# A change to a kernel

A Trainium2 kernel in raw Bass for eight cores. Each change is traced through the code before it is run; then its result is given, and at the end why.

## The inputs

From the reference program:

~~~python
kernel_name = 'mk_seq_preln_d1_jaxref_r4_9e2440'
~~~

The reference program's inputs, by name, type and shape, before any split over the cores:

~~~text
L0_attn_x: float32 [2, 1024, 512]
L0_attn_wq: float32 [512, 512]
L0_attn_wk: float32 [512, 128]
L0_attn_wv: float32 [512, 128]
L0_attn_wo: float32 [512, 512]
L0_ffn_gate_W_packed: int32 [4096, 256]
L0_ffn_gate_scales: float32 [4096, 16]
L0_ffn_up_W_packed: int32 [4096, 256]
L0_ffn_up_scales: float32 [4096, 16]
L0_ffn_down_W_packed: int32 [512, 2048]
L0_ffn_down_scales: float32 [512, 128]
~~~

## The kernel

This version passes the check below. Parts that the changes do not touch are left out, as marked.

~~~python
from contextlib import ExitStack
import concourse.bass as bass
import numpy as np
from concourse import mybir
F32 = mybir.dt.float32
F32R = mybir.dt.float32r
BF16 = mybir.dt.bfloat16
FP8 = mybir.dt.float8e5
I32 = mybir.dt.int32
U32 = mybir.dt.uint32
U8 = mybir.dt.uint8
ALU = mybir.AluOpType
ACT = mybir.ActivationFunctionType
AX_X = mybir.AxisListType.X
P = 128
CORES = 8
B, T, D = 2, 1024, 512
HEADS, KV_HEADS, HD = 16, 4, 32
REP = HEADS // KV_HEADS
KV = KV_HEADS * HD
MLP, QBLOCK = 4096, 32
DC = D // P
BANK = 512
EPS = 1e-5
MASKED = -1e30
GELU_C, GELU_A = 0.7978845608028654, 0.044715
SHARE = CORES // B
OWN = T // SHARE
OWN_TILES = OWN // P
KEY_TILES = T // P
TILES = OWN_TILES + KEY_TILES
STEP = P // SHARE
VW = 2 * HD + 2
ROPE_W = 2 * HD
GROUPS = QBLOCK // 2
WORDS = 3 * D
QUARTER = P // (D // QBLOCK)
CODE_SCALE = float(2 ** 14)
PADDED = P + 2
W_RING, W_EARLY, W_AHEAD, VALUES = 3, 2, 2, 3
def block_kernel(nc, x_own_in, x_keys_in, wq_in, wk_in, wv_in, wo_in, rope_in, mask_q_in, mask_k_in, codes_in,
                 gu_scales_in, dn_scales_in, out):
    with ExitStack() as ctx:
        def sem(name):
            return ctx.enter_context(nc.semaphore(name))
        def sems(prefix, names):
            return (sem(prefix + n) for n in names.split())
        def in_scope(scope):
            return lambda name, cols, dt=F32: scope.enter_context(nc.sbuf_tensor(name, [P, cols], dt))
        sb = in_scope(ctx)
# ... lines 51 to 55 left out
        stats = sb("stats", 2 * 6)
        mean_var = sb("mean_var", TILES * 2)
        neg_mean = sb("neg_mean", TILES)
        var_eps = sb("var_eps", TILES)
        rstd = sb("rstd", TILES)
# ... lines 61 to 63 left out
        max_parts = [sb(f"max_parts{r}", REP * 2, F32R) for r in range(4)]
        xn = [sb(f"xn{r}", D) for r in range(2)]
# ... lines 66 to 77 left out
        with ExitStack() as scope_ab:
            sb = in_scope(scope_ab)
            q_nat = [sb(f"q_nat{r}", D) for r in range(OWN_TILES)]
            v_parts = sb("v_parts", KV_HEADS * KEY_TILES * VW, F32R)
            k_stack = sb("k_stack", KV_HEADS * T, F32R)
            q_parts = [sb(f"q_parts{r}", 2 * REP * 4 * HD, F32R) for r in range(2)]
            q_stacks = [sb(f"q_stacks{n}", 2 * REP * P, F32R) for n in range(OWN_TILES * KV_HEADS // 2)]
# ... lines 85 to 92 left out
                rope = sb("rope", TILES * ROPE_W)
# ... lines 94 to 97 left out
            with ExitStack() as scope_b:
# ... lines 99 to 102 left out
                gu_hi = [sb(f"gu_hi{r}", 4 * D, F32R) for r in range(2)]
                gu_lo = [sb(f"gu_lo{r}", 4 * D, F32R) for r in range(2)]
                probs = [sb(f"probs{r}", BANK) for r in range(4)]
                probs_hi = [sb(f"probs_hi{r}", BANK, F32R) for r in range(4)]
                probs_lo = [sb(f"probs_lo{r}", BANK, F32R) for r in range(4)]
                out_t = [sb(f"out_t{r}", BANK) for r in range(2)]
                inv_sum = sb("inv_sum", REP)
                xt_hi, xt_lo = sb("xt_hi", DC * OWN, F32R), sb("xt_lo", DC * OWN, F32R)
        sb = in_scope(ctx)
# ... lines 112 to 116 left out
        psum = ctx.enter_context(nc.psum_tensor("psum", [P, 8 * BANK], F32))
        def bank(n, cols=BANK, at=0):
            return psum[:, n * BANK + at:n * BANK + at + cols]
        own_dma, rope_dma, mask_dma, wo_dma = sems("", "own_dma rope_dma mask_dma wo_dma")
# ... lines 121 to 124 left out
        dn_s_dma, out_dma = sems("", "dn_s_dma out_dma")
        w_hi_done, w_lo_done = ([sem(f"w_{part}_{n}_done") for n in ("kv", "q")] for part in ("hi", "lo"))
        pool_consts, wo_hi_done, wo_lo_done = sems("", "pool_consts wo_hi_done wo_lo_done")
        a_stats, a_mean, a_neg_mean, a_veps, a_rstd, a_xn, a_xt_ps, a_xt_hi, a_xt_lo, a_proj, a_v_hi, a_rope, \
            a_rotated, a_k_hi, a_k_parts, a_kt_ps, a_kt_sb = sems(
                "a_", "stats mean neg_mean veps rstd xn xt_ps xt_hi xt_lo proj v_hi rope "
                      "rotated k_hi k_parts kt_ps kt_sb")
        b_q_hi, b_q_parts, b_qt_ps, b_by_query, b_part_max, b_max, b_max_hi, b_max_parts, b_mt_ps, b_mt_sb, \
            b_by_key, b_exp, b_hi, b_hi_dve, b_lo_pool, b_lo_dve, b_pv, b_out_sb, b_out_ps, b_inv, b_joined, \
            b_scaled = sems("b_", "q_hi q_parts qt_ps by_query part_max max max_hi max_parts mt_ps mt_sb by_key exp hi "
                                  "hi_dve lo_pool lo_dve pv out_sb out_ps inv joined scaled")
        b_qt_sb = [sem(f"b_qt_sb{r}") for r in range(2)]
        c_at_ps, c_at_hi, c_at_lo, c_proj, c_x, c_stats, c_mean, c_veps, c_rstd, c_xn, c_xt_ps, c_xt_hi, c_xt_lo = sems(
            "c_", "at_ps at_hi at_lo proj x stats mean veps rstd xn xt_ps xt_hi xt_lo")
# ... lines 139 to 141 left out
        d_gate, d_up, d_square, d_inner, d_tanh, d_gelu, d_y, d_y_hi, d_y_lo, d_down, d_sum, d_out = sems(
            "d_", "gate up square inner tanh gelu y y_hi y_lo down sum out")
        def wait(eng, semaphore, value):
            if value > 0:
                eng.wait_ge(semaphore, value)
        def f32(ap):
            return ap.bitcast(F32)
        def heads_of(ap, n):
            return ap.rearrange("p (h d) -> p h d", h=n)
        def halves(ap, n):
            return ap.rearrange("p (h a d) -> p h a d", h=n, a=2)
        HALF, BEFORE_OWN = KEY_TILES // 2, 4
        tiles = [(False, n) for n in range(BEFORE_OWN)] + [(True, n) for n in range(OWN_TILES)] + [
            (False, n) for n in range(BEFORE_OWN, KEY_TILES)]
        def tile_at(i):
            return tiles[i] if 0 <= i < TILES else (None, None)
        def rows_of(own, n):
            return (x_own if own else x_keys)[:, n * D:(n + 1) * D]
        def rope_of(own, n):
            return (n if own else OWN_TILES + n) * ROPE_W
        def w_piece(buf, own):
            return buf[:, 0:DC * D] if own else buf[:, DC * D:DC * (D + 2 * KV)]
        def w_chunk(buf, own, c):
            cols = D if own else 2 * KV
            return w_piece(buf, own)[:, c * cols:(c + 1) * cols]
        def v_part(t, at, cols):
            return v_parts[:].rearrange("p (g t c) -> p g t c", g=KV_HEADS, c=VW)[:, :, t, at:at + cols]
        def queries_of(pair):
            qt, g = unit(2 * pair)
            return heads_of(q_nat[qt][:, g * P:(g + 2) * P], 2 * REP)
        UNITS = OWN_TILES * KV_HEADS
        A_XN, A_XT, A_HI, A_LO, A_PROJ, A_ROPE, A_ROT, A_V = 0, 1, 1, 1, 2, 3, 3, 3
        A_K_HI, A_K_LO, A_KT, A_KT_SB = 4, 4, 5, 6
        OWN_DONE = BEFORE_OWN + OWN_TILES + A_ROT
        Q_HI, Q_LO, Q_T, Q_SB = OWN_DONE, OWN_DONE, OWN_DONE, OWN_DONE + 1
        PAIRS = UNITS // 2
        KV_CHUNKS, Q_CHUNKS = ([(own, c) for c in range(DC)] for own in (False, True))
        W_HI_AT = {0: KV_CHUNKS, 3: Q_CHUNKS[:2], 4: Q_CHUNKS[2:]}
        W_LO_AT = {1: KV_CHUNKS, 4: Q_CHUNKS[:2], 5: Q_CHUNKS[2:]}
        SLOTS_A = range(max(TILES + A_KT_SB, Q_SB + PAIRS))
        def unit(u):
            return u // KV_HEADS, u % KV_HEADS
# ... lines 184 to 196 left out
        CHUNKS = len(chunks)
        FIRST = [min(j for j, (v, _) in enumerate(chunks) if v == u) for u in range(UNITS)]
        LAST = [max(j for j, (v, _) in enumerate(chunks) if v == u) for u in range(UNITS)]
        def chunk_cols(j):
            kb, skip, before = chunks[j][1][-1]
            return before + REP * (P - skip)
        pieces = [(u, h, c) for u in range(UNITS) for h in range(REP) for c in range(unit(u)[0] + 1)]
        LEAD_MAXIMA, LAG_PV, LAG_OUT_SB, LAG_OUT_PS, LAG_SCALED = 2, 3, 4, 5, 6
        RATES = (3, 1.143)
        piece_slot, at = [], FIRST[-1] - LEAD_MAXIMA - 2 + 1e-6
        for u, _, _ in reversed(pieces):
            piece_slot.insert(0, int(np.floor(at)))
            at -= 1 / RATES[unit(u)[0]]
        LEAD_B = -piece_slot[0]
        maxima_at = {FIRST[u] - LEAD_MAXIMA: u for u in range(UNITS)}
        C_AT, C_PROJ, C_X, C_XN, C_XT, C_LAST = 1, 3, 4, 5, 6, 7
        c_base = [LAST[(t + 1) * KV_HEADS - 1] + LAG_SCALED for t in range(OWN_TILES)]
        C_PARTS = [(range(KV_HEADS),), (range(KV_HEADS - 1), range(KV_HEADS - 1, KV_HEADS))]
        AHEAD = 4
        def c_parts(j, lag):
            return [(t, part) for t in range(OWN_TILES) for part in range(len(C_PARTS[t]))
                    if c_base[t] + lag - (AHEAD if part + 1 < len(C_PARTS[t]) else 0) == j]
        def part_count(t, part):
            return sum(len(C_PARTS[s]) for s in range(t)) + part + 1
        def part_columns(t, part):
            return C_PARTS[t][part][0] * P, len(C_PARTS[t][part]) * P
        SLOTS_B = range(-LEAD_B, c_base[-1] + C_LAST + 1)
        FIRST_B = TILES + A_PROJ - 1
        START_B = FIRST_B + LEAD_B
        SLOTS = range(START_B + SLOTS_B[-1] + 1)
        def pieces_at(j):
            return [n for n in range(len(pieces)) if piece_slot[n] == j]
        def last_piece(n):
            return n + 1 == len(pieces) or pieces[n + 1][0] != pieces[n][0]
        def maxima_of(u):
            return neg_part[u % 4][:].rearrange("p (h c) -> p h c", h=REP)
        def c_tile(j, lag):
            return c_base.index(j - lag) if j - lag in c_base else None
# ... lines 235 to 247 left out
        place_of, joined = {}, False
# ... lines 249 to 256 left out
        def item_place(kind, n, part):
            return place_of[kind, n] if (kind, n) in place_of else c_banks[kind][part]
        def item_bank(kind, n, part=0):
            return item_place(kind, n, part)[0]
        def wait_item_bank(eng, kind, n, part=0):
            eng.wait_ge(*item_place(kind, n, part)[1])
        def low_on_dve(j):
            return j % 4 == 3
        def high_on_dve(j):
            return j % 3 == 0 and j > 8
        def wait_high(eng, j):
            before = sum(high_on_dve(i) == high_on_dve(j) for i in range(j + 1))
            eng.wait_ge(b_hi_dve if high_on_dve(j) else b_hi, before)
        def wait_low(eng, j):
            if j >= 0:
                before = sum(low_on_dve(i) == low_on_dve(j) for i in range(j + 1))
                eng.wait_ge(b_lo_dve if low_on_dve(j) else b_lo_pool, before)
        PACK_AT = {-4: 0, -3: 1, c_base[-1] + C_AT: 2, c_base[-1] + C_PROJ: 3}
        UNPACK_AT = {6: 0, 18: 1, c_base[-1] + C_XT: 2}
        W_FULL_AT = {s: (n // 2, n % 2) for n, s in enumerate((16, 22, 28, 34))}
        W_HI_PART_AT = {s + 1: v for s, v in W_FULL_AT.items()}
        W_LO_PART_AT = {s + 2: v for s, v in W_FULL_AT.items()}
        WARM_START, WARM_NORM, WARM_SPLIT = 8, 30, 12
        WO_AT = 6
        def wo_chunk(buf, c):
            return buf[:, c * D:(c + 1) * D]
        def low_part(eng, j, done):
            n, r = chunk_cols(j), j % 4
            wait_high(eng, j)
            eng.tensor_tensor(probs_lo[r][:, 0:n], probs[r][:, 0:n], f32(probs_hi[r][:, 0:n]),
                              ALU.subtract).then_inc(done, 1)
        def value_columns(q, m):
            return values[q % VALUES][:, m * 2 * P:(m + 1) * 2 * P].bitcast(FP8)
        def scale_columns(src, m):
            return src[:, m * 2 * P:(m + 1) * 2 * P].unsqueeze(1).broadcast_to([P, 4, 2 * P])
        def weight_order(q, m):
            if m == 2:
                return 2 * W_EARLY + 3 * q - max(0, 2 * (q - (GROUPS - W_AHEAD)))
            return 2 * q + m if q < W_EARLY else 2 * W_EARLY + 3 * (q - W_AHEAD) + 1 + m
        def weight_slot(q, m):
            return w32[weight_order(q, m) % W_RING]
        def high_part(q, m):
            return dn_hi[q % 2][:] if m == 2 else gu_hi[q % 2][:, m * 2 * D:(m + 1) * 2 * D]
        def low_part_of(q, m):
            return dn_lo[q % 2][:] if m == 2 else gu_lo[q % 2][:, m * 2 * D:(m + 1) * 2 * D]
        def wait_part_free(eng, q, m):
            wait(eng, (d_gate, d_up, d_down)[m], q - 1)
        GATE, UP, UNPACKED, GU_SCALES, DN_SCALES = (0, 1), 2, 3, 4, 5
# ... lines 305 to 307 left out
            def load_keys(n):
                sp.dma_start(x_keys[:, n * D:(n + 1) * D], x_keys_in[n * P:(n + 1) * P, :]).then_inc(keys_dma[n], 16)
# ... lines 310 to 341 left out
        def _(pool):
            pool.memset(minus_half[:], -0.5).then_inc(pool_consts, 1)
            pool.memset(ident[:], 0.0).then_inc(pool_consts, 1)
            pool.memset(ident_bf[:], 0.0).then_inc(pool_consts, 1)
            for r in range(2):
                pool.memset(f32(k_parts[r][:].rearrange("p (g c) -> p g c", g=KV_HEADS)[:, :, 0:HD]), 0.0
                            ).then_inc(pool_consts, 1)
                pool.memset(f32(q_parts[r][:].rearrange("p (h c) -> p h c", h=2 * REP)[:, :, 0:HD]), 0.0
                            ).then_inc(pool_consts, 1)
            ones = v_parts[:].rearrange("p (b c) -> p b c", c=VW)
            pool.memset(f32(ones[:, :, 2 * HD:2 * HD + 1]), 1.0).then_inc(pool_consts, 1)
            pool.memset(f32(ones[:, :, 2 * HD + 1:VW]), 0.0).then_inc(pool_consts, 1)
            pool.wait_ge(pool_consts, 9)
            for r in range(2):
                pool.memset(f32(k_parts[r][:].rearrange("p (g c) -> p g c", g=KV_HEADS)[:, :, 0:2]), 1.0
                            ).then_inc(pool_consts, 1)
            for m in (ident[:], ident_bf[:]):
                pool.affine_select(out=m, in_=m, compare_op=ALU.not_equal, fill=1.0, base=0,
                                   pattern=[[-1, P]], channel_multiplier=1).then_inc(pool_consts, 1)
            pool.wait_ge(pool_consts, 13)
            pool.tensor_copy(ident_r[:], ident[:]).then_inc(pool_consts, 1)
            def inverse_deviation(n, mean_sem, veps_sem, rstd_sem):
                pool.wait_ge(mean_sem, n + 1)
                pool.tensor_scalar(var_eps[:, n:n + 1], mean_var[:, 2 * n + 1:2 * n + 2], EPS, None,
                                   ALU.add).then_inc(veps_sem, 1)
                pool.wait_ge(veps_sem, n + 1)
                pool.tensor_tensor(rstd[:, n:n + 1], var_eps[:, n:n + 1], minus_half[:],
                                   ALU.pow).then_inc(rstd_sem, 1)
# ... lines 370 to 399 left out
            def weight_low(q, m):
                pool.wait_ge(w_hi_part, weight_order(q, m) + 1)
                wait_part_free(pool, q, m)
                pool.tensor_tensor(low_part_of(q, m), weight_slot(q, m)[:], f32(high_part(q, m)),
                                   ALU.subtract).then_inc(w_lo_part, 1)
            def maximum_parts(n):
                u, _, c = pieces[n]
                maximum = maxima_of(u)[:, :, 0]
                if c > 0:
                    maximum = neg_max[u % 4][:]
                    pool.wait_ge(b_max, u - KV_HEADS + 1)
                else:
                    pool.wait_ge(b_part_max, n + 1)
                wait(pool, b_mt_ps, u - 3)
                both = max_parts[u % 4][:].rearrange("p (h s) -> p h s", h=REP)
                pool.tensor_copy(both[:, :, 0], maximum).then_inc(b_max_hi, 1)
                pool.wait_ge(b_max_hi, u + 1)
                pool.tensor_tensor(both[:, :, 1], maximum, f32(both[:, :, 0]), ALU.subtract).then_inc(b_max_parts, 1)
            def phase_b(j):
                if 0 <= (c := j - WO_AT - 1) < DC:
                    pool.wait_ge(wo_hi_done, c + 1)
                    pool.tensor_tensor(wo_chunk(wo_lo, c), wo_chunk(wo_raw, c), f32(wo_chunk(wo_hi, c)),
                                       ALU.subtract).then_inc(wo_lo_done, 1)
                if 0 <= j - 2 < CHUNKS and not low_on_dve(j - 2):
                    low_part(pool, j - 2, b_lo_pool)
                for n in pieces_at(j - 1):
                    if last_piece(n):
                        maximum_parts(n)
                if (t := c_tile(j, C_X)) is not None:
                    inverse_deviation(t, c_mean, c_veps, c_rstd)
                if j in W_LO_PART_AT:
                    weight_low(*W_LO_PART_AT[j])
# ... lines 432 to 447 left out
        def _(act):
# ... lines 449 to 451 left out
            def w_high(own, c):
                act.wait_ge(w_dma[own], 16 if own else 32)
                act.activation(w_chunk(w_hi, own, c), w_chunk(w_raw, own, c), ACT.Copy).then_inc(w_hi_done[own], 1)
            def phase_a(j):
                i = j - A_V
                own, n = tile_at(i)
                if own is False:
                    act.wait_ge(a_rstd, i + 1)
                    act.wait_ge(a_proj, i + 1)
                    act.activation(v_part(n, 0, HD), heads_of(bank(2 + i % 2, KV, KV), KV_HEADS),
                                   ACT.Copy, scale=rstd[:, i:i + 1]).then_inc(a_v_hi, 1)
                own, n = tile_at(j - A_KT_SB)
                if own is False:
                    act.wait_ge(a_kt_ps, n + 1)
                    act.activation(k_stack[:].rearrange("p (g t) -> p g t", g=KV_HEADS)[:, :, n * P:(n + 1) * P],
                                   bank(6 + n % 2).rearrange("p (g t) -> p g t", g=KV_HEADS),
                                   ACT.Copy).then_inc(a_kt_sb, 1)
                own, n = tile_at(j - A_K_HI)
                if own is False:
                    act.wait_ge(a_rotated, j - A_K_HI + 1)
                    wait(act, a_kt_ps, n - 1)
                    slots = k_parts[n % 2][:].rearrange("p (g s d) -> p g s d", g=KV_HEADS, s=4)
                    act.activation(slots[:, :, 1:3, :], heads_of(k_nat[n % 2][:], KV_HEADS).unsqueeze(2)
# ... lines 475 to 499 left out
            def pack(q):
                act.wait_ge(codes_dma[q % 2], 16 * (q // 2 + 1))
                wait(act, s_values, q - 1)
                act.activation(packed[q % 2][:].bitcast(U8),
                               codes[q % 2][:].bitcast(U8).rearrange("p (w b) -> p w b", b=4)[:, :, 0],
                               ACT.Copy).then_inc(s_packed, 1)
            def scales(q):
                act.wait_ge(gu_s_dma[q % 2], 16 * (q // 2 + 1))
                wait(act, w_full, weight_order(q - 1, 1) + 1)
                act.activation(bank(GU_SCALES), gu_s[q % 2][:], ACT.Copy, scale=CODE_SCALE).then_inc(s_scale, 1)
            def weight_high(q, m):
                act.wait_ge(w_full, weight_order(q, m) + 1)
                wait_part_free(act, q, m)
                act.activation(high_part(q, m), weight_slot(q, m)[:], ACT.Copy).then_inc(w_hi_part, 1)
            def phase_b(j):
                if 0 <= (c := j - WO_AT) < DC:
                    act.wait_ge(wo_dma, 16)
                    act.activation(wo_chunk(wo_hi, c), wo_chunk(wo_raw, c), ACT.Copy).then_inc(wo_hi_done, 1)
                if j - 1 in maxima_at:
                    u = maxima_at[j - 1]
                    act.wait_ge(b_mt_ps, u + 1)
                    act.activation(q_stack[u][0:2, :], bank(item_bank("maxima", u))[0:2, :],
                                   ACT.Copy).then_inc(b_mt_sb, 1)
                if 0 <= j - 1 < CHUNKS and not high_on_dve(j - 1):
                    n, r = chunk_cols(j - 1), (j - 1) % 4
                    act.wait_ge(b_exp, j)
                    wait(act, b_pv, j - 4)
                    act.activation(probs_hi[r][:, 0:n], probs[r][:, 0:n], ACT.Copy).then_inc(b_hi, 1)
                if 0 <= j < CHUNKS:
                    n = chunk_cols(j)
                    act.wait_ge(b_by_key, j + 1)
                    wait_low(act, j - 4)
                    act.activation(probs[j % 4][:, 0:n], bank(3 + j % 2, n), ACT.Exp).then_inc(b_exp, 1)
                if j - LAG_OUT_SB in LAST:
                    u = LAST.index(j - LAG_OUT_SB)
                    act.wait_ge(b_pv, LAST[u] + 1)
                    wait(act, b_out_ps, u - 1)
                    act.activation(out_t[u % 2][0:VW, :], bank(5 + u % 2)[0:VW, :], ACT.Copy).then_inc(b_out_sb, 1)
                for t, part in c_parts(j, C_AT):
                    at, cols = part_columns(t, part)
                    act.wait_ge(c_at_ps, part_count(t, part))
                    act.activation(lhs_hi[t][:, at:at + cols], bank(item_bank("c_at", t, part), cols, at),
                                   ACT.Copy).then_inc(c_at_hi, 1)
                if (t := c_tile(j, C_XT)) is not None:
                    act.wait_ge(c_xt_ps, t + 1)
                    act.activation(xt_hi[:].rearrange("p (c t) -> p c t", c=DC)[:, :, t * P:(t + 1) * P],
                                   bank(item_bank("c_xt", t)).rearrange("p (c t) -> p c t", c=DC),
                                   ACT.Copy).then_inc(c_xt_hi, 1)
                if j in PACK_AT:
                    pack(PACK_AT[j])
                if j in W_HI_PART_AT:
                    weight_high(*W_HI_PART_AT[j])
# ... lines 552 to 580 left out
        def _(dve):
            def moments(rows, n, stats_sem, mean_sem):
                st = stats[:, 6 * (n % 2):6 * (n % 2) + 6]
                dve.bn_stats(st, rows).then_inc(stats_sem, 1)
                dve.wait_ge(stats_sem, n + 1)
                dve.bn_aggr(mean_var[:, 2 * n:2 * n + 2], st).then_inc(mean_sem, 1)
            def phase_a(j):
# ... lines 588 to 596 left out
                if own is not None:
                    r, heads = i % 2, HEADS if own else KV_HEADS
                    if i == 0:
                        dve.wait_ge(rope_dma, 16)
                    dve.wait_ge(a_rstd, i + 1)
                    dve.wait_ge(a_proj, i + 1)
                    if not own:
                        dve.wait_ge(a_v_hi, n + 1)
                        dve.scalar_tensor_tensor(v_part(n, HD, HD), heads_of(bank(2 + r, KV, KV), KV_HEADS),
                                                 rstd[:, i:i + 1], f32(v_part(n, 0, HD)), ALU.mult, ALU.subtract)
                    wait(dve, a_rotated, i - 1)
                    for which, dst in enumerate((by_cos[r], by_sin[r])):
                        at = rope_of(own, n) + which * HD
                        last = dve.scalar_tensor_tensor(
                            heads_of(dst[:, 0:heads * HD], heads), heads_of(bank(2 + r, heads * HD), heads),
                            rstd[:, i:i + 1], rope[:, at:at + HD].unsqueeze(1).broadcast_to([P, heads, HD]),
                            ALU.mult, ALU.mult)
                    last.then_inc(a_rope, 1)
                i = j - A_LO
                if 0 <= i < TILES:
                    r = i % 2
                    dve.wait_ge(a_xt_hi, i + 1)
                    dve.tensor_tensor(lhs_lo[r][:], bank(r), f32(lhs_hi[r][:]), ALU.subtract).then_inc(a_xt_lo, 1)
                for own, c in W_LO_AT.get(j, ()):
# ... lines 621 to 627 left out
            def row_maximum(n):
                u, h, c = pieces[n]
                if h == 0 and c == 0:
                    wait(dve, b_max_parts, u - 3)
                dve.wait_ge(b_by_query, n + 1)
                dve.tensor_reduce(maxima_of(u)[:, h:h + 1, c], bank(item_bank("piece", n)).unsqueeze(1), axis=AX_X,
                                  op=ALU.max, negate=True).then_inc(b_part_max, 1)
            def unpacking(q):
                src = packed[q % 2][:].rearrange("p (m c) -> p m c", m=3)
                low, high = (values[q % VALUES][:].rearrange("p (m n c) -> p m n c", m=3, n=2)[:, :, n]
                             for n in range(2))
                b3, s3, h3 = (t[:].rearrange("p (m c) -> p m c", m=3)[:, :, 0:P] for t in (bits, signs, high_bits))
                if q >= W_EARLY:
                    s3 = h3 = bank(UNPACKED, WORDS // 4).bitcast(U32).rearrange("p (m c) -> p m c", m=3)
                return src, low, high, b3, s3, h3
            def unpack_low_bits(q):
                src, _, _, b3, s3, _ = unpacking(q)
                dve.wait_ge(s_packed, q + 1)
                wait(dve, s_values, q)
                dve.tensor_scalar(s3, src, 4, 0x80808080, ALU.logical_shift_left, ALU.bitwise_and)
                dve.tensor_scalar(b3, src, 1, 0x0E0E0E0E, ALU.logical_shift_left,
                                  ALU.bitwise_and).then_inc(s_low_bits, 1)
            def unpack_low(q):
                _, low, _, b3, s3, _ = unpacking(q)
                if q >= VALUES:
                    dve.wait_ge(w_full, weight_order(q - VALUES, 2) + 1)
                dve.wait_ge(s_low_bits, q + 1)
                dve.tensor_tensor(low, b3, s3, ALU.bitwise_or).then_inc(s_low, 1)
            def unpack_high_bits(q):
                src, _, _, _, _, h3 = unpacking(q)
                dve.wait_ge(s_low, q + 1)
                dve.tensor_scalar(h3, src, 3, 0x0E0E0E0E, ALU.logical_shift_right,
                                  ALU.bitwise_and).then_inc(s_high_bits, 1)
            def unpack_high(q):
                src, _, high, _, _, h3 = unpacking(q)
                dve.wait_ge(s_high_bits, q + 1)
                dve.scalar_tensor_tensor(high, src, 0x80808080, h3, ALU.bitwise_and,
                                         ALU.bitwise_or).then_inc(s_values, 1)
            def unpack(q):
                unpack_low_bits(q)
                unpack_low(q)
                unpack_high_bits(q)
                unpack_high(q)
            def full_weights(q, m):
# ... lines 672 to 676 left out
                if m == 2:
                    dve.wait_ge(s_dn_scale, 1)
                    dve.tensor_tensor(
                        weight_slot(q, m)[:].rearrange("p (n c) -> p n c", n=2),
                        value_columns(q, m).rearrange("p (n c) -> p n c", n=2),
                        bank(DN_SCALES).unsqueeze(1).broadcast_to([P, 2, D]), ALU.mult).then_inc(w_full, 1)
                elif q < W_EARLY:
                    dve.wait_ge(gu_s_dma[q % 2], 16)
                    dve.scalar_tensor_tensor(dst, values4, CODE_SCALE, scale_columns(gu_s[q % 2], m), ALU.mult,
                                             ALU.mult).then_inc(w_full, 1)
                else:
                    dve.wait_ge(s_scale, q - W_EARLY + 1)
                    dve.tensor_tensor(dst, values4, scale_columns(bank(GU_SCALES), m),
                                      ALU.mult).then_inc(w_full, 1)
            def phase_b(j):
                for n in pieces_at(j - 1):
                    row_maximum(n)
                if 0 <= j - 1 < CHUNKS and high_on_dve(j - 1):
                    n, r = chunk_cols(j - 1), (j - 1) % 4
                    dve.wait_ge(b_exp, j)
                    wait(dve, b_pv, j - 4)
                    dve.tensor_copy(probs_hi[r][:, 0:n], probs[r][:, 0:n]).then_inc(b_hi_dve, 1)
                if 0 <= j - 2 < CHUNKS and low_on_dve(j - 2):
                    low_part(dve, j - 2, b_lo_dve)
                for n in pieces_at(j - 1):
                    u, _, c = pieces[n]
                    if last_piece(n) and c > 0:
                        dve.wait_ge(b_part_max, n + 1)
                        dve.tensor_reduce(neg_max[u % 4][:], maxima_of(u), axis=AX_X, op=ALU.min).then_inc(b_max, 1)
                if j in UNPACK_AT:
                    unpack(UNPACK_AT[j])
                if j - LAG_SCALED in LAST:
                    u = LAST.index(j - LAG_SCALED)
                    qt, g = unit(u)
                    parts = bank(item_bank("out", u), REP * VW).rearrange("p (h c) -> p h c", h=REP)
                    inv = inv_sum[:].unsqueeze(2).broadcast_to([P, REP, HD])
                    dst = heads_of(attn[qt][:, g * P:(g + 1) * P], REP)
                    dve.wait_ge(b_out_ps, u + 1)
                    dve.tensor_reduce(dst, parts[:, :, 0:2 * HD].rearrange("p h (s d) -> p h d s", s=2), axis=AX_X,
                                      op=ALU.add).then_inc(b_joined, 1)
                    dve.reciprocal(inv_sum[:], parts[:, :, 2 * HD]).then_inc(b_inv, 1)
                    dve.wait_ge(b_joined, u + 1)
                    dve.wait_ge(b_inv, u + 1)
                    dve.tensor_tensor(dst, dst, inv, ALU.mult).then_inc(b_scaled, 1)
                for t, part in c_parts(j, C_AT):
                    at, cols = part_columns(t, part)
                    dve.wait_ge(c_at_hi, part_count(t, part))
                    dve.tensor_tensor(lhs_lo[t][:, at:at + cols], bank(item_bank("c_at", t, part), cols, at),
                                      f32(lhs_hi[t][:, at:at + cols]), ALU.subtract).then_inc(c_at_lo, 1)
                if (t := c_tile(j, C_X)) is not None:
                    x = rows_of(True, t)
                    dve.wait_ge(c_proj, t + 1)
                    dve.tensor_tensor(x, x, bank(item_bank("c_proj", t)), ALU.add).then_inc(c_x, 1)
                    dve.wait_ge(c_x, t + 1)
                    moments(x, t, c_stats, c_mean)
                if (t := c_tile(j, C_XN)) is not None:
                    dve.wait_ge(c_rstd, t + 1)
                    dve.tensor_scalar(xn[t][:], rows_of(True, t), mean_var[:, 2 * t:2 * t + 1], rstd[:, t:t + 1],
                                      ALU.subtract, ALU.mult).then_inc(c_xn, 1)
                if (t := c_tile(j, C_LAST)) is not None:
                    dve.wait_ge(c_xt_hi, t + 1)
                    dst, hi = (b[:].rearrange("p (c t) -> p c t", c=DC)[:, :, t * P:(t + 1) * P]
                               for b in (xt_lo, xt_hi))
                    dve.tensor_tensor(dst, bank(item_bank("c_xt", t)).rearrange("p (c t) -> p c t", c=DC), f32(hi),
                                      ALU.subtract).then_inc(c_xt_lo, 1)
                if j in W_FULL_AT:
                    full_weights(*W_FULL_AT[j])
# ... lines 744 to 774 left out
        def _(pe):
            pe.wait_ge(pool_consts, 14)
            def keep_warm(n):
                for _ in range(n):
                    pe.matmul(bank(7, P), ident_r[:], ident_r[:], start=True, stop=True)
            def split_product(dst, lhs, rhs, lhs_low_done=None, chunks=range(DC)):
                passes = [(0, b, c) for c in chunks for b in range(2)] + [(1, 0, c) for c in chunks]
                for k, (a, b, c) in enumerate(passes):
                    if lhs_low_done and k == 2 * len(chunks):
                        pe.wait_ge(*lhs_low_done)
                    mm = pe.matmul(dst, lhs(a, c), rhs(b, c), start=k == 0 and c == 0,
                                   stop=k == len(passes) - 1 and c == DC - 1)
                return mm
            def phase_a(j):
# ... lines 789 to 797 left out
                if 0 <= i < TILES:
                    r = i % 2
                    pe.wait_ge(a_xn, i + 1)
                    wait(pe, a_xt_lo, i - 1)
                    for c in range(DC):
                        tr = pe.transpose(bank(r, P, c * P), xn[r][:, c * P:(c + 1) * P], ident[:])
                    tr.then_inc(a_xt_ps, 1)
                i = j - A_PROJ
                own, n = tile_at(i)
                if own is not None:
                    r, cols = i % 2, D if own else 2 * KV
                    pe.wait_ge(w_lo_done[own], DC)
                    pe.wait_ge(a_xt_hi, i + 1)
                    wait(pe, a_rope, i - 1)
                    split_product(bank(2 + r, cols), lambda a, c: (lhs_hi, lhs_lo)[a][r][:, c * P:(c + 1) * P],
                                  lambda b, c: w_piece((w_hi, w_lo)[b], own)[:, c * cols:(c + 1) * cols],
                                  (a_xt_lo, i + 1)).then_inc(a_proj, 1)
                u = j - Q_T
                if 0 <= u < PAIRS:
                    pe.wait_ge(b_q_parts, u + 1)
                    for half in b_qt_sb:
                        wait(pe, half, u)
                    for h in range(2 * REP):
                        mm = pe.matmul(bank(4, P, h * P), q_parts[u % 2][:, h * P:(h + 1) * P], ident_r[:],
                                       start=True, stop=True)
                    mm.then_inc(b_qt_ps, 1)
            def scores_by_query(n):
                u, h, c = pieces[n]
# ... lines 826 to 836 left out
            def scores_by_key(j):
# ... lines 838 to 842 left out
                for kb, skip, before in parts:
# ... lines 844 to 850 left out
                    if diagonal:
                        mm = pe.matmul(dst.rearrange("p (h q) -> p h q", h=REP)[:, :, 0:STEP], ident_bf[:],
                                       mask_k[:].rearrange("p (h q) -> p h q", h=REP), start=False, stop=True)
                mm.then_inc(b_by_key, 1)
            def values_product(j):
                u, parts = chunks[j]
                g = unit(u)[1]
                acc = bank(5 + u % 2)[0:VW, :].rearrange("p (h q) -> p h q", h=REP)
                if j == FIRST[u]:
                    wait(pe, b_out_sb, u - 1)
                wait_low(pe, j)
                for kb, skip, before in parts:
                    n = REP * (P - skip)
                    at = (g * KEY_TILES + kb) * VW
                    for k, part in enumerate((probs_hi, probs_lo)):
                        mm = pe.matmul(acc[:, :, skip:], v_parts[:, at:at + VW],
                                       part[j % 4][:, before:before + n].rearrange("p (h q) -> p h q", h=REP),
                                       start=kb == 0 and k == 0,
                                       stop=j == LAST[u] and (kb, skip, before) == parts[-1] and k == 1)
                mm.then_inc(b_pv, 1)
            def phase_b(j):
                if j == -LEAD_B:
                    pe.wait_ge(mask_dma, 32)
                if j == 0:
                    pe.wait_ge(a_rope, TILES)
                    for half in b_qt_sb:
                        pe.wait_ge(half, PAIRS)
                    pe.wait_ge(a_kt_sb, KEY_TILES)
                if 0 <= j < CHUNKS:
                    scores_by_key(j)
                for n in pieces_at(j):
                    scores_by_query(n)
                if j in maxima_at:
                    u = maxima_at[j]
                    pe.wait_ge(b_max_parts, u + 1)
                    wait_item_bank(pe, "maxima", u)
                    for h in range(REP):
                        mm = pe.matmul(bank(item_bank("maxima", u), P, h * P)[0:2, :],
                                       max_parts[u % 4][:, 2 * h:2 * h + 2], ident_r[:], start=True, stop=True)
                    mm.then_inc(b_mt_ps, 1)
                if 0 <= j - LAG_PV < CHUNKS:
                    values_product(j - LAG_PV)
                if j - LAG_OUT_PS in LAST:
                    u = LAST.index(j - LAG_OUT_PS)
                    pe.wait_ge(b_out_sb, u + 1)
                    wait_item_bank(pe, "out", u)
                    for h in range(REP):
                        tr = pe.transpose(bank(item_bank("out", u), VW, h * VW), out_t[u % 2][0:VW, h * P:(h + 1) * P],
                                          ident[0:VW, 0:VW])
                    tr.then_inc(b_out_ps, 1)
                for t, part in c_parts(j, C_AT):
                    pe.wait_ge(b_scaled, t * KV_HEADS + C_PARTS[t][part][-1] + 1)
                    wait_item_bank(pe, "c_at", t, part)
                    for c in C_PARTS[t][part]:
                        tr = pe.transpose(bank(item_bank("c_at", t, part), P, c * P), attn[t][:, c * P:(c + 1) * P],
                                          ident[:])
                    tr.then_inc(c_at_ps, 1)
                for t, part in c_parts(j, C_PROJ):
                    pe.wait_ge(wo_lo_done, DC)
                    pe.wait_ge(c_at_hi, part_count(t, part))
                    if part == 0:
                        wait_item_bank(pe, "c_proj", t)
                    mm = split_product(bank(item_bank("c_proj", t)),
                                       lambda a, c: (lhs_hi, lhs_lo)[a][t][:, c * P:(c + 1) * P],
                                       lambda b, c: (wo_hi, wo_lo)[b][:, c * D:(c + 1) * D],
                                       (c_at_lo, part_count(t, part)), C_PARTS[t][part])
                    if part + 1 == len(C_PARTS[t]):
                        mm.then_inc(c_proj, 1)
                        if t == OWN_TILES - 1:
                            keep_warm(WARM_NORM)
                if (t := c_tile(j, C_XT)) is not None:
                    pe.wait_ge(c_xn, t + 1)
                    wait_item_bank(pe, "c_xt", t)
                    for c in range(DC):
                        tr = pe.transpose(bank(item_bank("c_xt", t), P, c * P), xn[t][:, c::DC], ident[:])
                    tr.then_inc(c_xt_ps, 1)
                    if t == OWN_TILES - 1:
                        keep_warm(WARM_SPLIT)
# ... lines 929 to 969 left out
def rope_tables():
    freqs = (1.0 / np.float32(10000.0) ** (np.arange(0, HD, 2, dtype=np.float32) / np.float32(HD))).astype(np.float32)
    angle = np.arange(T, dtype=np.float32)[:, None] * freqs[None, :]
    cos, sin = np.cos(angle), np.sin(angle)
    q = np.concatenate([cos, cos, sin, -sin], axis=1)
    return q.astype(np.float32), (q / np.float32(np.sqrt(HD))).astype(np.float32)
def bfloat16_bits(mask):
    return (mask.view(np.uint32) >> 16).astype(np.uint16)
def kernel(**inputs):
# ... lines 979 to 997 left out
    for core in range(CORES):
        b, r = core // SHARE, core % SHARE
        x = a["attn_x"][b]
        own = SHARE * np.arange(P) + r
        mask_q = np.where(np.arange(BANK)[None, :] > own[:, None], np.float32(MASKED), np.float32(0))
        mask_k = np.where(np.arange(P)[:, None] > own[None, :STEP], np.float32(MASKED), np.float32(0))
        per_core.append({
            "x_own": x[r::SHARE], "x_keys": x, "rope": np.concatenate([rope_q[r::SHARE], rope_k]),
            "mask_q": bfloat16_bits(mask_q), "mask_k": bfloat16_bits(np.tile(mask_k, (1, REP)))})
# ... lines 1007 to 1011 left out
    args = [nc.dram_tensor(f"in_{n}", in_maps[0][f"in_{n}"].shape, mybir.dt.from_np(in_maps[0][f"in_{n}"].dtype),
                           kind="ExternalInput").ap() for n in names]
    out = nc.dram_tensor("out", (OWN, D), F32, kind="ExternalOutput").ap()
# ... lines 1015 to 1017 left out
    for core in range(CORES):
# ... lines 1019 to 1021 left out
~~~

## The check

Each version is built for the chip and then run in the instruction-level simulator with its race detector on. The run must end, and the outputs must be finite and agree with the reference within bounds. A version can fail by a data race, a semaphore race, a deadlock, NaN or inf, wrong values, a read of memory that it has not written, or a refusal by the build. The simulator fills memory that was never written with NaN and refuses most reads of bytes that still belong to an earlier tile.

## Change 1, to the kernel above

~~~diff
--- before.py
+++ after.py
@@ -30,7 +30,7 @@
 KEY_TILES = T // P
 TILES = OWN_TILES + KEY_TILES
 STEP = P // SHARE
-VW = 2 * HD + 2
+VW = HD + 2
 ROPE_W = 2 * HD
 GROUPS = QBLOCK // 2
 WORDS = 3 * D
@@ -78,7 +78,7 @@
         with ExitStack() as scope_ab:
             sb = in_scope(scope_ab)
             q_nat = [sb(f"q_nat{r}", D) for r in range(OWN_TILES)]
-            v_parts = sb("v_parts", KV_HEADS * KEY_TILES * VW, F32R)
+            v_parts = sb("v_parts", KV_HEADS * KEY_TILES * VW)
             k_stack = sb("k_stack", KV_HEADS * T, F32R)
             q_parts = [sb(f"q_parts{r}", 2 * REP * 4 * HD, F32R) for r in range(2)]
             q_stacks = [sb(f"q_stacks{n}", 2 * REP * P, F32R) for n in range(OWN_TILES * KV_HEADS // 2)]
@@ -103,8 +103,6 @@
                 gu_hi = [sb(f"gu_hi{r}", 4 * D, F32R) for r in range(2)]
                 gu_lo = [sb(f"gu_lo{r}", 4 * D, F32R) for r in range(2)]
                 probs = [sb(f"probs{r}", BANK) for r in range(4)]
-                probs_hi = [sb(f"probs_hi{r}", BANK, F32R) for r in range(4)]
-                probs_lo = [sb(f"probs_lo{r}", BANK, F32R) for r in range(4)]
                 out_t = [sb(f"out_t{r}", BANK) for r in range(2)]
                 inv_sum = sb("inv_sum", REP)
                 xt_hi, xt_lo = sb("xt_hi", DC * OWN, F32R), sb("xt_lo", DC * OWN, F32R)
@@ -125,14 +123,14 @@
         dn_s_dma, out_dma = sems("", "dn_s_dma out_dma")
         w_hi_done, w_lo_done = ([sem(f"w_{part}_{n}_done") for n in ("kv", "q")] for part in ("hi", "lo"))
         pool_consts, wo_hi_done, wo_lo_done = sems("", "pool_consts wo_hi_done wo_lo_done")
-        a_stats, a_mean, a_neg_mean, a_veps, a_rstd, a_xn, a_xt_ps, a_xt_hi, a_xt_lo, a_proj, a_v_hi, a_rope, \
+        a_stats, a_mean, a_neg_mean, a_veps, a_rstd, a_xn, a_xt_ps, a_xt_hi, a_xt_lo, a_proj, a_v, a_rope, \
             a_rotated, a_k_hi, a_k_parts, a_kt_ps, a_kt_sb = sems(
-                "a_", "stats mean neg_mean veps rstd xn xt_ps xt_hi xt_lo proj v_hi rope "
+                "a_", "stats mean neg_mean veps rstd xn xt_ps xt_hi xt_lo proj v rope "
                       "rotated k_hi k_parts kt_ps kt_sb")
         b_q_hi, b_q_parts, b_qt_ps, b_by_query, b_part_max, b_max, b_max_hi, b_max_parts, b_mt_ps, b_mt_sb, \
-            b_by_key, b_exp, b_hi, b_hi_dve, b_lo_pool, b_lo_dve, b_pv, b_out_sb, b_out_ps, b_inv, b_joined, \
-            b_scaled = sems("b_", "q_hi q_parts qt_ps by_query part_max max max_hi max_parts mt_ps mt_sb by_key exp hi "
-                                  "hi_dve lo_pool lo_dve pv out_sb out_ps inv joined scaled")
+            b_by_key, b_exp, b_pv, b_out_sb, b_out_ps, b_inv, b_scaled = sems(
+                "b_", "q_hi q_parts qt_ps by_query part_max max max_hi max_parts mt_ps mt_sb by_key exp pv out_sb "
+                      "out_ps inv scaled")
         b_qt_sb = [sem(f"b_qt_sb{r}") for r in range(2)]
         c_at_ps, c_at_hi, c_at_lo, c_proj, c_x, c_stats, c_mean, c_veps, c_rstd, c_xn, c_xt_ps, c_xt_hi, c_xt_lo = sems(
             "c_", "at_ps at_hi at_lo proj x stats mean veps rstd xn xt_ps xt_hi xt_lo")
@@ -201,7 +199,7 @@
             kb, skip, before = chunks[j][1][-1]
             return before + REP * (P - skip)
         pieces = [(u, h, c) for u in range(UNITS) for h in range(REP) for c in range(unit(u)[0] + 1)]
-        LEAD_MAXIMA, LAG_PV, LAG_OUT_SB, LAG_OUT_PS, LAG_SCALED = 2, 3, 4, 5, 6
+        LEAD_MAXIMA, LAG_PV, LAG_OUT_SB, LAG_OUT_PS, LAG_SCALED = 2, 2, 3, 4, 5
         RATES = (3, 1.143)
         piece_slot, at = [], FIRST[-1] - LEAD_MAXIMA - 2 + 1e-6
         for u, _, _ in reversed(pieces):
@@ -260,17 +258,6 @@
             return item_place(kind, n, part)[0]
         def wait_item_bank(eng, kind, n, part=0):
             eng.wait_ge(*item_place(kind, n, part)[1])
-        def low_on_dve(j):
-            return j % 4 == 3
-        def high_on_dve(j):
-            return j % 3 == 0 and j > 8
-        def wait_high(eng, j):
-            before = sum(high_on_dve(i) == high_on_dve(j) for i in range(j + 1))
-            eng.wait_ge(b_hi_dve if high_on_dve(j) else b_hi, before)
-        def wait_low(eng, j):
-            if j >= 0:
-                before = sum(low_on_dve(i) == low_on_dve(j) for i in range(j + 1))
-                eng.wait_ge(b_lo_dve if low_on_dve(j) else b_lo_pool, before)
         PACK_AT = {-4: 0, -3: 1, c_base[-1] + C_AT: 2, c_base[-1] + C_PROJ: 3}
         UNPACK_AT = {6: 0, 18: 1, c_base[-1] + C_XT: 2}
         W_FULL_AT = {s: (n // 2, n % 2) for n, s in enumerate((16, 22, 28, 34))}
@@ -280,11 +267,6 @@
         WO_AT = 6
         def wo_chunk(buf, c):
             return buf[:, c * D:(c + 1) * D]
-        def low_part(eng, j, done):
-            n, r = chunk_cols(j), j % 4
-            wait_high(eng, j)
-            eng.tensor_tensor(probs_lo[r][:, 0:n], probs[r][:, 0:n], f32(probs_hi[r][:, 0:n]),
-                              ALU.subtract).then_inc(done, 1)
         def value_columns(q, m):
             return values[q % VALUES][:, m * 2 * P:(m + 1) * 2 * P].bitcast(FP8)
         def scale_columns(src, m):
@@ -349,8 +331,8 @@
                 pool.memset(f32(q_parts[r][:].rearrange("p (h c) -> p h c", h=2 * REP)[:, :, 0:HD]), 0.0
                             ).then_inc(pool_consts, 1)
             ones = v_parts[:].rearrange("p (b c) -> p b c", c=VW)
-            pool.memset(f32(ones[:, :, 2 * HD:2 * HD + 1]), 1.0).then_inc(pool_consts, 1)
-            pool.memset(f32(ones[:, :, 2 * HD + 1:VW]), 0.0).then_inc(pool_consts, 1)
+            pool.memset(ones[:, :, HD:HD + 1], 1.0).then_inc(pool_consts, 1)
+            pool.memset(ones[:, :, HD + 1:VW], 0.0).then_inc(pool_consts, 1)
             pool.wait_ge(pool_consts, 9)
             for r in range(2):
                 pool.memset(f32(k_parts[r][:].rearrange("p (g c) -> p g c", g=KV_HEADS)[:, :, 0:2]), 1.0
@@ -420,8 +402,6 @@
                     pool.wait_ge(wo_hi_done, c + 1)
                     pool.tensor_tensor(wo_chunk(wo_lo, c), wo_chunk(wo_raw, c), f32(wo_chunk(wo_hi, c)),
                                        ALU.subtract).then_inc(wo_lo_done, 1)
-                if 0 <= j - 2 < CHUNKS and not low_on_dve(j - 2):
-                    low_part(pool, j - 2, b_lo_pool)
                 for n in pieces_at(j - 1):
                     if last_piece(n):
                         maximum_parts(n)
@@ -459,7 +439,7 @@
                     act.wait_ge(a_rstd, i + 1)
                     act.wait_ge(a_proj, i + 1)
                     act.activation(v_part(n, 0, HD), heads_of(bank(2 + i % 2, KV, KV), KV_HEADS),
-                                   ACT.Copy, scale=rstd[:, i:i + 1]).then_inc(a_v_hi, 1)
+                                   ACT.Copy, scale=rstd[:, i:i + 1]).then_inc(a_v, 1)
                 own, n = tile_at(j - A_KT_SB)
                 if own is False:
                     act.wait_ge(a_kt_ps, n + 1)
@@ -520,15 +500,10 @@
                     act.wait_ge(b_mt_ps, u + 1)
                     act.activation(q_stack[u][0:2, :], bank(item_bank("maxima", u))[0:2, :],
                                    ACT.Copy).then_inc(b_mt_sb, 1)
-                if 0 <= j - 1 < CHUNKS and not high_on_dve(j - 1):
-                    n, r = chunk_cols(j - 1), (j - 1) % 4
-                    act.wait_ge(b_exp, j)
-                    wait(act, b_pv, j - 4)
-                    act.activation(probs_hi[r][:, 0:n], probs[r][:, 0:n], ACT.Copy).then_inc(b_hi, 1)
                 if 0 <= j < CHUNKS:
                     n = chunk_cols(j)
                     act.wait_ge(b_by_key, j + 1)
-                    wait_low(act, j - 4)
+                    wait(act, b_pv, j - 3)
                     act.activation(probs[j % 4][:, 0:n], bank(3 + j % 2, n), ACT.Exp).then_inc(b_exp, 1)
                 if j - LAG_OUT_SB in LAST:
                     u = LAST.index(j - LAG_OUT_SB)
@@ -600,10 +575,6 @@
                         dve.wait_ge(rope_dma, 16)
                     dve.wait_ge(a_rstd, i + 1)
                     dve.wait_ge(a_proj, i + 1)
-                    if not own:
-                        dve.wait_ge(a_v_hi, n + 1)
-                        dve.scalar_tensor_tensor(v_part(n, HD, HD), heads_of(bank(2 + r, KV, KV), KV_HEADS),
-                                                 rstd[:, i:i + 1], f32(v_part(n, 0, HD)), ALU.mult, ALU.subtract)
                     wait(dve, a_rotated, i - 1)
                     for which, dst in enumerate((by_cos[r], by_sin[r])):
                         at = rope_of(own, n) + which * HD
@@ -691,13 +662,6 @@
             def phase_b(j):
                 for n in pieces_at(j - 1):
                     row_maximum(n)
-                if 0 <= j - 1 < CHUNKS and high_on_dve(j - 1):
-                    n, r = chunk_cols(j - 1), (j - 1) % 4
-                    dve.wait_ge(b_exp, j)
-                    wait(dve, b_pv, j - 4)
-                    dve.tensor_copy(probs_hi[r][:, 0:n], probs[r][:, 0:n]).then_inc(b_hi_dve, 1)
-                if 0 <= j - 2 < CHUNKS and low_on_dve(j - 2):
-                    low_part(dve, j - 2, b_lo_dve)
                 for n in pieces_at(j - 1):
                     u, _, c = pieces[n]
                     if last_piece(n) and c > 0:
@@ -708,16 +672,13 @@
                 if j - LAG_SCALED in LAST:
                     u = LAST.index(j - LAG_SCALED)
                     qt, g = unit(u)
-                    parts = bank(item_bank("out", u), REP * VW).rearrange("p (h c) -> p h c", h=REP)
+                    sums = bank(item_bank("out", u), REP * VW).rearrange("p (h c) -> p h c", h=REP)
                     inv = inv_sum[:].unsqueeze(2).broadcast_to([P, REP, HD])
                     dst = heads_of(attn[qt][:, g * P:(g + 1) * P], REP)
                     dve.wait_ge(b_out_ps, u + 1)
-                    dve.tensor_reduce(dst, parts[:, :, 0:2 * HD].rearrange("p h (s d) -> p h d s", s=2), axis=AX_X,
-                                      op=ALU.add).then_inc(b_joined, 1)
-                    dve.reciprocal(inv_sum[:], parts[:, :, 2 * HD]).then_inc(b_inv, 1)
-                    dve.wait_ge(b_joined, u + 1)
+                    dve.reciprocal(inv_sum[:], sums[:, :, HD]).then_inc(b_inv, 1)
                     dve.wait_ge(b_inv, u + 1)
-                    dve.tensor_tensor(dst, dst, inv, ALU.mult).then_inc(b_scaled, 1)
+                    dve.tensor_tensor(dst, sums[:, :, 0:HD], inv, ALU.mult).then_inc(b_scaled, 1)
                 for t, part in c_parts(j, C_AT):
                     at, cols = part_columns(t, part)
                     dve.wait_ge(c_at_hi, part_count(t, part))
@@ -809,6 +770,7 @@
                     pe.wait_ge(w_lo_done[own], DC)
                     pe.wait_ge(a_xt_hi, i + 1)
                     wait(pe, a_rope, i - 1)
+                    wait(pe, a_v, sum(not own for own, _ in tiles[:max(0, i - 1)]))
                     split_product(bank(2 + r, cols), lambda a, c: (lhs_hi, lhs_lo)[a][r][:, c * P:(c + 1) * P],
                                   lambda b, c: w_piece((w_hi, w_lo)[b], own)[:, c * cols:(c + 1) * cols],
                                   (a_xt_lo, i + 1)).then_inc(a_proj, 1)
@@ -858,15 +820,13 @@
                 acc = bank(5 + u % 2)[0:VW, :].rearrange("p (h q) -> p h q", h=REP)
                 if j == FIRST[u]:
                     wait(pe, b_out_sb, u - 1)
-                wait_low(pe, j)
+                pe.wait_ge(b_exp, j + 1)
                 for kb, skip, before in parts:
                     n = REP * (P - skip)
                     at = (g * KEY_TILES + kb) * VW
-                    for k, part in enumerate((probs_hi, probs_lo)):
-                        mm = pe.matmul(acc[:, :, skip:], v_parts[:, at:at + VW],
-                                       part[j % 4][:, before:before + n].rearrange("p (h q) -> p h q", h=REP),
-                                       start=kb == 0 and k == 0,
-                                       stop=j == LAST[u] and (kb, skip, before) == parts[-1] and k == 1)
+                    mm = pe.matmul(acc[:, :, skip:], v_parts[:, at:at + VW],
+                                   probs[j % 4][:, before:before + n].rearrange("p (h q) -> p h q", h=REP),
+                                   start=kb == 0, stop=j == LAST[u] and (kb, skip, before) == parts[-1])
                 mm.then_inc(b_pv, 1)
             def phase_b(j):
                 if j == -LEAD_B:
~~~

### Trace

1. The diff in order.
 - `VW` goes 66 → 34 and `v_parts` becomes F32: 4·8·34 = 1088 columns, 4352 B per partition (8448 before).
 - `probs_hi`/`probs_lo` are dropped (16384 B in scope_b).
 - `a_v_hi` becomes `a_v`; `b_hi, b_hi_dve, b_lo_pool, b_lo_dve, b_joined` disappear.
 - The lags become PV 2, OUT_SB 3, OUT_PS 4, SCALED 5, so `c_base` drops by one.
 - The helpers `low_on_dve`, `high_on_dve`, `wait_high`, `wait_low`, `low_part` and their callers on three engines go.
 - The Pool ones and zeros move to columns HD and HD+1.
 - ACT's Exp waits `b_pv, j - 3`.
 - DVE's phase_a loses the wait on `a_v_hi` and the low V write.
 - DVE's scaling reads PSUM directly.
 - PE gains a wait on `a_v` before the projection and `b_exp, j + 1` before the values product, which is now one F32 matmul per part.

2. Shapes. `v_part(n, 0, HD)` is [P, 4, 32]; ones sit at column 32, zeros at 33. The stationary slice is `v_parts[:, at:at + VW]`, 34 columns; `acc` is `bank(5 + u % 2)[0:34, :]`; `out_t[...][0:34]` is filled from it. The transpose writes 34 columns at `h * VW`, 136 in all, inside one bank. `reciprocal` reads `sums[:, :, HD]`, [P, 4]. The multiply has dst, PSUM input and broadcast all [P, 4, 32], with only one PSUM input. Both matmul operands are F32, which PE can load. Legal and fully written.

3. Is the `probs` ring safe? Exp(j) writes `probs[j % 4]`, last read by product j-4. `wait(act, b_pv, j - 3)` means products 0..j-4 are done. For j = 3 the wait is skipped and slot 3 is new; for j = 4 it needs 1; for j = 10 it needs 7, covering product 6. Product j waits `b_exp, j + 1`. That pair closes both directions.

4. Can the new lags deadlock? In slot j PE issues scores j, then product j-2, which needs Exp(j-2). ACT's Exp(j) needs product j-4, issued by PE in slot j-2. ACT's out copy for LAST = j-3 needs product j-3, issued in PE slot j-1. PE's transpose at lag 4 needs that copy, from ACT slot j-1; DVE scales at lag 5. Every wait points to an earlier slot. No cycle appears in the printed lines.

5. Accumulation. `start=kb == 0` clears once per unit, assuming one part with kb 0 per unit; the chunk builder is left out. The former `k == 0` term is unneeded with one pass. The bank's next unit waits `b_out_sb, u - 1` at FIRST[u]. Sound.

6. `inv_sum` and `attn`: the multiply waits `b_inv, u + 1`, which covers the same-engine read the Trainium skill's VectorE page says a DRAIN does not make safe. `dst` is written once, then `b_scaled` publishes it to PE. The lost `b_joined` only guarded the removed reduce.

7. The added PE wait. Tile i reuses bank 2 + i%2, last used by tile i-2. `tiles[:max(0, i - 1)]` holds tiles 0..i-2. For i = 2 it counts 1; for i = 6 (indices 0..4, one own) it counts 4; for i = 9 it counts 6. ACT increments `a_v` once per key tile in order. Correct against the next projection.

8. What else did the removed `dve.wait_ge(a_v_hi, n + 1)` order? It held DVE until ACT had finished reading V from bank 2 + i%2. Now, for key tile i, ACT waits `a_rstd` and `a_proj` ≥ i+1 and reads `bank(2 + i % 2, KV, KV)`, columns 128..255. DVE waits the same two, then `a_rotated, i - 1`, and reads `bank(2 + r, heads * HD)`, columns 0..127 of the same bank, all 128 partitions. For i = 0 both are released by `a_proj` = 1 (DVE also by `rope_dma`); for i = 6 both by `a_proj` = 7; for i = 9 both by `a_proj` = 10. No printed line orders them.

9. Are two reads of disjoint columns harmless? The Trainium skill's PSUM page says no: ScalarE read against VectorE read on one bank and quadrant raises `PSUM_COLLISION`, disjoint columns included, and readers mostly get wrong data. Elsewhere the printed code keeps ACT and DVE apart on a shared bank: DVE's `lhs_lo` waits `a_xt_hi`, and the `c_at` and `c_xt` subtractions wait `c_at_hi` and `c_xt_hi`. This is a bank conflict by the hardware rule; whether the detector reports a read against a read is not shown.

10. The second loss: `a_rope` no longer implies V was read. At j = 0 PE waits `a_rope, TILES`, both `b_qt_sb` and `a_kt_sb, KEY_TILES`, then scores write bank 3, used by tile 9. ACT's `a_kt_sb` 8 is issued at slot 15, after its V copy of tile 9 at slot 12, on a strict FIFO, so that copy precedes it. Bank 3 closes. The products read `v_parts` behind `b_exp`, also a later ACT instruction.

11. Query pieces start at slot FIRST_B = 10 + 2 - 1 = 11, while ACT copies V of tile 8 (bank 2) in that same slot. If an item takes bank 2 in slot 11 gated only by `a_rope`, PE's write would race ACT's read. The gates are in the omitted lines 235-256, so this remains open; the diff does not touch them.

12. Overlays. `k_stack` and what follows shift down 4096 B and scope_b's tail another 16384 B. `out_t` and `xt_hi` are first written long after the j = 0 barrier. The buffers made after scope_ab closes overlay from its base; their sizes (lines 112 to 116) are not printed, so whether they reach `gu_hi` cannot be formed.

13. Weighing. Values, ring, lags and shapes hold. The earliest fault is step 8: from the first key tile, ACT and DVE read one PSUM bank with no order, where a wait used to separate them. Step 11 is a possible companion on the same lost edge. Forecast: a data race of the PSUM bank kind, with real doubt because read against read may go unreported.

Verdict before the run: it fails with a data race (chance of passing: 46 in 100).

### Result

The version failed with a data race.

~~~text
PsumBankConflict: PSUM bank conflict (core 0): Activation READ(psum) and the earlier DVE READ(psum) both use PSUM bank 2, partitions 0-31, and nothing orders them: the earlier instruction is DVE instruction #16 and engine Activation is only synchronized with DVE instructions through #11.
Prior Instruction I-1229 : DVE TensorScalarPtr out=[dt.float32@by_sin0_set:[[512, 128], [1, 128]]] in=[dt.float32@psum_set+1024:[[4096, 128], [1, 128]], dt.float32@rstd_set:[[10, 128], [1, 1]], dt.float32@rope_set+160:[[640, 128], [0, 4], [1, 32]]] op0=AluOpType.mult reverse0=False op1=AluOpType.mult reverse1=False apply_transpose=False is_tensor_scalar_addr=False is_scalar_tensor_tensor=True is_tensor_tensor_scan=False negate_second_output=False  update:S[a_rope]++1
Current Instruction I-539 : ACT Activation wait:S[a_proj]>=1 out=[dt.float32@v_parts_set:[[1088, 128], [272, 4], [1, 32]]] in=[dt.float32@psum_set+1152:[[4096, 128], [1, 128]], 0, dt.float32@rstd_set:[[10, 128], [1, 1]], 0] func=ActivationFunctionType.Copy  update:S[a_v]++1
~~~

## Trying a fix

Step 8 found this: the message's bank 2 readers are tile 0's ACT V copy behind `a_proj` >= 1 and DVE's by_sin product, its `a_rope` increment. Restoring the removed wait, as `a_v` >= `n + 1` on key tiles, puts DVE after ACT.

~~~diff
--- before.py
+++ after.py
@@ -576,4 +576,6 @@
                     dve.wait_ge(a_rstd, i + 1)
                     dve.wait_ge(a_proj, i + 1)
+                    if not own:
+                        dve.wait_ge(a_v, n + 1)
                     wait(dve, a_rotated, i - 1)
                     for which, dst in enumerate((by_cos[r], by_sin[r])):
~~~

ACT raises `a_v` once per key tile in order, so `n + 1` names this tile's copy, issued before any ACT wait on DVE's product. `a_rope` again implies that V was read, which closes step 11 too. No new cycle or space arises. Doubt remains over a second fault: the left-out gate of the out banks, now read by the multiply, and the shifted overlays of step 12. Chance of passing: 75 in 100.

The patched version failed with a data race.

~~~text
RaceCondition: Single-core race (core 0)
WRITE(inv_sum) without proper synchronization with prior op READ(inv_sum) which is DVE instruction #145, but this WRITE is only synchronized with DVE instructions through #144.
Prior Instruction I-1509 : DVE TensorTensor wait:S[b_inv]>=6 out=[dt.float32@attn1_set+128:[[512, 128], [1, 128]]] in=[dt.float32@psum_set:[[4096, 128], [34, 4], [1, 32]], dt.float32@inv_sum_set:[[4, 128], [1, 4], [0, 32]]] op=AluOpType.mult  update:S[b_scaled]++1
Current Instruction I-1515 : DVE Reciprocal wait:S[b_out_ps]>=7 out=[dt.float32@inv_sum_set:[[4, 128], [1, 4]]] in=[dt.float32@psum_set+544:[[4096, 128], [34, 4]]]  update:S[b_inv]++1
~~~

### A second try, on top of the first

The run shows the first fault gone: no bank conflict is reported, and a second fault of the change, hidden until now, appears. Unit 5's multiply, DVE #145 with its `b_inv` >= 6 wait, reads `inv_sum`. Unit 6's reciprocal waits only `b_out_ps` >= 7, rewrites `inv_sum`, and is ordered through #144. The change removed the `tensor_reduce` and the `b_joined` wait, and with `low_part` the `b_lo_dve` increments that PE waited for; no wait now orders unit 5's multiply before unit 6's reciprocal. Step 6 checked only the read after the write. `b_scaled` rises once per multiply in unit order, so unit u needs count u before its reciprocal: 6 for unit 6, none for unit 0. No other printed DVE pair reuses a one-copy buffer this way; `unpack_low_bits` already waits `s_values`, q.

~~~diff
--- before.py
+++ after.py
@@ -679,4 +679,5 @@
                     dst = heads_of(attn[qt][:, g * P:(g + 1) * P], REP)
                     dve.wait_ge(b_out_ps, u + 1)
+                    wait(dve, b_scaled, u)
                     dve.reciprocal(inv_sum[:], sums[:, :, HD]).then_inc(b_inv, 1)
                     dve.wait_ge(b_inv, u + 1)
~~~

The wait makes the multiply of unit u-1 complete before `inv_sum` is rewritten, and the existing `b_inv` wait covers the other direction. The count comes from earlier instructions on the same queue, so it cannot deadlock. What remains is the end of the kernel, which this run did not reach: the buffers opened after scope_ab over the shifted layout, and the left-out gates. A pass is more likely than not. Chance of passing: 77 in 100.

The patched version passed the check.

The pass confirms both waits together: no bank conflict or `inv_sum` race is reported, and the layout shift of step 12 did no harm in this run; the patched version was not run on a chip. The patch cures both faults. It gives up the overlap of ACT's V copy and DVE's rope products on key tiles. PE's added `a_v` wait is now redundant. Two `inv_sum` buffers indexed by u % 2 could replace the second wait, untried.

## Why change 1 failed

The Trainium skill's PSUM page decides the first fault: two engines may not touch one bank and quadrant together, reads and disjoint columns included. The deleted `a_v_hi` wait had kept them apart.

The second rule is that a buffer may be rewritten only after its last reader is ordered before the write, on one engine too. For units 5 and 6 that order came from the old `low_part` on DVE, whose `b_lo_dve` increment PE waited for before it raised `b_out_ps`; the old `tensor_reduce` standing between the two gave none.

A chip would be harmed by the first fault wherever the two reads overlap in time: the page gives `PSUM_COLLISION` and mostly wrong data. This kernel's overlap was not run there. The second fault is what the detector reported; that it changes values on a chip was not shown here.

The trace in hindsight. The forecast was right. Step 8 decided it, with the exact pair and bank; step 9 supplied the rule.

Step 1: "callers on three engines" is false. The helpers were called on Pool, ACT, DVE and PE (PE through `wait_low`), so four.

Step 4: "Every wait points to an earlier slot" is false. `act.wait_ge(b_by_key, j + 1)` is met by scores issued in the same slot j; no cycle follows, as PE issues them first.

Step 6 missed the second fault: it checked that the multiply reads `inv_sum` after the reciprocal, and not that the next unit's reciprocal writes after that read.

The result settles step 9's doubt: read against read is reported. Step 11's possible companion rests on unprinted gates and was never shown. The patched version lacks that lost edge, since its `a_rope` follows `a_v`. Steps 5 and 12 rested on left-out lines.

To carry over. When a removed computation takes a wait with it, list every pair of engines that wait ordered, and check two readers on different engines of one PSUM bank and quadrant as well as writers, even on disjoint columns. Then check which instructions on its own engine were ordered through the waits and increments that went with it.
